# A change to a kernel

A Trainium2 kernel in raw Bass. Each change is traced through the code before it is run; then its result is given, and at the end why.

## The kernel

This version passes the check below. Parts that the changes do not touch are left out, as marked.

~~~python
from contextlib import ExitStack
import concourse.bass as bass
from concourse import mybir
ALU = mybir.AluOpType
ACT = mybir.ActivationFunctionType
F32 = mybir.dt.float32
BF16 = mybir.dt.bfloat16
I32 = mybir.dt.int32
AX = mybir.AxisListType.X
DVE = (mybir.EngineType.DVE,)
PE = (mybir.EngineType.PE,)
SP = (mybir.EngineType.SP,)
P = 128
U = 5
# ... lines 15 to 17 left out
def gps_layer(nc, x, src, dst, edge_weight, gnn_W, gnn_b, Wq, Wk, Wv, Wm, W1, W2, g1, b1, g2, b2,
              gate_w, gate_b, ew1, ew2, ew3, out):
    N, C = x.shape
    KC = C // P
    NT = -(-N // P)
    LAST = N - (NT - 1) * P
    TURNS = NT // U
    E = src.shape[0]
    GE = 25
    EP = N // GE
    NG = E // (EP * GE)
# ... lines 29 to 37 left out
    NE = gate_w.shape[1]
    EH = ew1.shape[2]
    EHC = EH // P
    ETILES = (2 * N + NE * (P - 1)) // P
# ... lines 42 to 53 stand in the diff
        def sem(name):
            return ctx.enter_context(nc.semaphore(name))
        xn = sb("xn", [P, NT, C])
        xnT = sb("xnT", [P, KC, NT * P])
        agg = sb("agg", [P, NT, C])
        arena = sb("arena", [P, 2 * NT * C])
        rows = [arena[:, h * NT * C:h * NT * C + GT * C].rearrange("p (t c) -> p t c", c=C) for h in range(2)]
        ident = sb("ident", [P, P])
        iota = sb("iota", [P, P])
        iota1 = sb("iota1", [P, P])
        before = sb("before", [P, P])
        after = sb("after", [P, P])
# ... lines 66 to 80 left out
        values = sb("values", [P, U, KC, P + 1])
        KV = sb("KV", [P, KC, P + 1])
        KVd = sb("KVd", [P, KC, P + HPC])
        logits = sb("logits", [P, NT, NE])
        slots = sb("slots", [P, 2, NT], I32)
        slot_parts = sb("slot_parts", [P, 2, 2, NT], I32)
        token = sb("token", [P, NT, 2])
# ... lines 88 to 93 stand in the diff
        epsc = sb("epsc", [P, 1])
# ... lines 95 to 101 stand in the diff
        bin_f = sb("bin_f", [EP, NG * GE])
        piece = sb("piece", [EP, PIECES, NG * GE], BF16)
        in_bin = sb("in_bin", [EP, BINS, GE])
        count = sb("count", [EP, 1 + BINS * GE])
# ... lines 106 to 110 left out
        place_i = sb("place_i", [EP, 3, GE], I32)
# ... lines 112 to 116 left out
        pairs = [sb(f"pairs{h}", [1, 2, STEPS], I32) for h in range(2)]
        gather_i = [sb(f"gather_i{h}", [P, GT], I32) for h in range(2)]
# ... lines 119 to 121 left out
        hot = xn[:, :, :].rearrange("p t c -> p (t c)")[:, 0:STEPS * P].rearrange("p (k c) -> p k c", c=P)
        at = [NT * C]
        def ring(width, slots_=U, start=None):
            if start is not None:
                at[0] = start
            a = arena[:, at[0]:at[0] + slots_ * width].rearrange("p (s c) -> p s c", c=width)
            at[0] += slots_ * width
            return a
        tok = ring(C)
        feat = ring(C)
        neg = ring(C)
        wide = ring(2 * C)
        assert at[0] <= 2 * NT * C
        e_xT = ring(C, 2, 0)
        e_act = ring(EH, 2)
        e_hid = ring(EH, 2)
        e_y = ring(C, 2)
        e_space = xnT[:, :, :].rearrange("p k n -> p (k n)")
        slot_size = 2 * KC * EH + EHC * C
        e_slots = [arena[:, at[0] + s * slot_size:at[0] + (s + 1) * slot_size] for s in range(WS - 1)] + [e_space[:, 0:slot_size]]
        e_w1, e_w2, e_w3 = ([a[:, b:b + n] for a in e_slots]
                            for b, n in ((0, KC * EH), (KC * EH, KC * EH), (2 * KC * EH, EHC * C)))
        assert at[0] + (WS - 1) * slot_size <= 2 * NT * C
        e_x = e_space[:, slot_size:slot_size + WS * C].rearrange("p (s c) -> p s c", c=C)
# ... lines 146 to 151 stand in the diff
        n3 = ring(C)
# ... lines 153 to 161 stand in the diff
            for s in shape:
                n *= s
            a = arena[:, r_at[0]:r_at[0] + n]
            r_at[0] += n
# ... lines 166 to 169 left out
        bank = [psum[:, i * 512:(i + 1) * 512] for i in range(8)]
# ... lines 171 to 176 left out
        edges_loaded, weights_loaded, first_weights, zero_pad = sem("edges_loaded"), sem("weights_loaded"), sem("first_weights"), sem("zero_pad")
        consts_ready, var_ready, std_ready, xn_ready, xn_stored = sem("consts_ready"), sem("var_ready"), sem("std_ready"), sem("xn_ready"), sem("xn_stored")
        x_loaded = [sem(f"x_loaded{i}") for i in range(TURNS)]
        gnn_turned, gnnT_ready = sem("gnn_turned"), sem("gnnT_ready")
        ring_tok, ring_turned, ring_feat, ring_kept = sem("ring_tok"), sem("ring_turned"), sem("ring_feat"), sem("ring_kept")
        ring_kv, ring_v, ring_kexp, ring_k = sem("ring_kv"), sem("ring_v"), sem("ring_kexp"), sem("ring_k")
        kv_summed, kvd_ready = sem("kv_summed"), sem("kvd_ready")
        counts_ready, prefix_ready, record_ready, ordered_ready, list_ready = sem("counts_ready"), sem("prefix_ready"), sem("record_ready"), sem("ordered_ready"), sem("list_ready")
        hot_ready, met, flushed, group_added = sem("hot_ready"), sem("met"), sem("flushed"), sem("group_added")
        gathered = [[sem(f"gathered{h}_{q}") for q in range(GT // GC)] for h in range(2)]
        scaled, places_ready, slot_hot_ready = sem("scaled"), sem("places_ready"), sem("slot_hot_ready")
        x_back, x_base = sem("x_back"), sem("x_base")
        ring_q, ring_qneg, ring_qexp, ring_qelu = sem("ring_q"), sem("ring_qneg"), sem("ring_qexp"), sem("ring_qelu")
        ring_att, ring_msg, ring_msgT, ring_msgT_sb = sem("ring_att"), sem("ring_msg"), sem("ring_msgT"), sem("ring_msgT_sb")
        ring_mm, ring_n1, ring_n1T, ring_n1T_sb = sem("ring_mm"), sem("ring_n1"), sem("ring_n1T"), sem("ring_n1T_sb")
        ring_h, ring_h_sb, ring_h2, ring_h2_read = sem("ring_h"), sem("ring_h_sb"), sem("ring_h2"), sem("ring_h2_read")
        ring_nbr, ring_nbrT, ring_nbrT_sb, ring_gnn, ring_gnn_sb, ring_x1 = sem("ring_nbr"), sem("ring_nbrT"), sem("ring_nbrT_sb"), sem("ring_gnn"), sem("ring_gnn_sb"), sem("ring_x1")
        ring_n3, n3_stored, ring_n3T, ring_n3T_sb, ring_gate, logits_made = sem("ring_n3"), sem("n3_stored"), sem("ring_n3T"), sem("ring_n3T_sb"), sem("ring_gate"), sem("logits_made")
        ring_var = [sem(f"ring_var{n}") for n in range(3)]
        ring_std = [sem(f"ring_std{n}") for n in range(3)]
# ... lines 197 to 209 stand in the diff
            return t + 1
        def tile_of(a, i, j):
            return a[:].rearrange("p (a b) c -> p a b c", b=U)[:, bass.ds(i, 1), j, :].rearrange("p a c -> p (a c)")
        def xnT_of(k, i, j):
            return xnT[:, k, :].rearrange("p (a b c) -> p a b c", b=U, c=P)[:, bass.ds(i, 1), j, :].rearrange("p a c -> p (a c)")
        def edges_of(a, g):
            return a.rearrange("p (g c) -> p g c", c=GE)[:, bass.ds(g, 1), :].rearrange("p g c -> p (g c)")
# ... lines 217 to 221 left out
        def _(sp):
            sp.sem_inc(n3_stored, 16)
            for i in range(TURNS - 1):
                sp.dma_start(xn[:, i * U:(i + 1) * U, :], x_tiles[:, i * U:(i + 1) * U, :]).then_inc(x_loaded[i], 16)
            sp.dma_start(xn[:, NT - U:NT - 1, :], x_tiles[:, NT - U:NT - 1, :]).then_inc(x_loaded[TURNS - 1], 16)
            sp.wait_ge(zero_pad, 1)
            sp.dma_start(xn[0:LAST, NT - 1, :], x[(NT - 1) * P:N, :]).then_inc(x_loaded[TURNS - 1], 16)
            chunks = "(k p) n -> p k n"
            for a, b in ((gnn_raw[:, :, :], gnn_W), (wkv[:, :, 0:C], Wk), (wkv[:, :, C:2 * C], Wv)):
                sp.dma_start(a, b.rearrange(chunks, p=P)).then_inc(first_weights, 16)
            for a, b in ((src_i, src), (dst_i, dst), (wgt[:, :], edge_weight)):
                sp.dma_start(a, b.rearrange("(p c) -> p c", p=EP)).then_inc(edges_loaded, 16)
            loads = [(wq[:, :, :], Wq.rearrange(chunks, p=P)), (wm[:, :, :], Wm.rearrange(chunks, p=P)),
                     (w1[:, :, :], W1.rearrange(chunks, p=P)),
                     (w2[:, :, :], W2.rearrange(chunks, p=P)), (gw[:, :, :], gate_w.rearrange(chunks, p=P)),
                     (g2r[:, :], g2.rearrange("(a c) -> a c", a=1).to_broadcast([P, C])),
                     (bias_row[:, 0, :], b2.rearrange("(a c) -> a c", a=1).to_broadcast([P, C])),
                     (bias_row[:, 1, :], gnn_b.rearrange("(a c) -> a c", a=1).to_broadcast([P, C])),
                     (gate_row[:, :], gate_b.rearrange("(a c) -> a c", a=1).to_broadcast([P, NE]))]
            for a, b in loads:
                sp.dma_start(a, b).then_inc(weights_loaded, 16)
            with nc.allow_non_contiguous_dma(reason="two short columns"):
                for k in range(KC):
                    sp.dma_start(g1c[:, k:k + 1], g1[k * P:(k + 1) * P].rearrange("(p a) -> p a", a=1)).then_inc(weights_loaded, 16)
                    sp.dma_start(b1c[:, k:k + 1], b1[k * P:(k + 1) * P].rearrange("(p a) -> p a", a=1)).then_inc(weights_loaded, 16)
            sp.wait_ge(xn_ready, TURNS)
# ... lines 248 to 253 stand in the diff
                else:
# ... lines 255 to 261 stand in the diff
                for a, tiles, rest in ((x_again, x_tiles, x), (xn_again, xn_tiles, xn_rows)):
                    sp.dma_start(a[:, 0:U - 1, :], tiles[:, i * U:i * U + U - 1, :]).then_inc(x_back, 16)
                    if i < TURNS - 1:
                        sp.dma_start(a[:, U - 1, :], tiles[:, i * U + U - 1, :]).then_inc(x_back, 16)
                    else:
                        sp.dma_start(a[0:LAST, U - 1, :], rest[(NT - 1) * P:N, :]).then_inc(x_back, 16)
                if i >= 1:
                    store_n3(i - 1)
            store_n3(TURNS - 1)
            def e_owner(q, s):
                return nc.values_load(owner[0:1, :].rearrange("p (a b) -> p a b", b=WS)[:, bass.ds(q, 1), s], engines=SP,
                                   min_val=0, max_val=NE - 1,
                                   skip_runtime_bounds_check_because="it is a minimum with NE - 1 of a count")
            def e_load_weights(e, s, kinds):
                for w, b, k in kinds:
                    sp.dma_start(w[s].rearrange("p (k n) -> p k n", k=k),
                                 b.rearrange("e (k p) n -> e p k n", p=P)[bass.ds(e, 1), :, :, :].rearrange("e p k n -> (e p) k n"))\
                        .then_inc(e_weights[s], 16)
            up, down = ((e_w1, ew1, KC), (e_w2, ew2, KC)), ((e_w3, ew3, EHC),)
            sp.wait_ge(slots_ready, 1)
            sp.wait_ge(n3_stored, 16 + 16 * TURNS + 16)
            for s in range(WS):
                if s == WS - 1:
                    sp.wait_ge(tokens_ready, 1)
                e_load_weights(e_owner(0, s), s, up + down)
            with sp.Fori(1, ETILES // WS) as q:
                for s in range(WS):
                    n = q * WS + s
                    e = e_owner(q, s)
                    sp.wait_ge(e_h2, n - WS + 3)
                    sp.nop(nofuse=True)
                    e_load_weights(e, s, up)
# ... lines 294 to 317 stand in the diff
                act.wait_ge(var_ready, i + 1)
                act.activation(x_root[:, 0, own], x_stat[:, own, 7], ACT.Sqrt, bias=epsc[:, 0:1]).then_inc(std_ready, 1)
            def slot_hot(g, part=0, parts=1):
                own = slice(part * GE // parts, (part + 1) * GE // parts)
# ... lines 322 to 324 left out
                for c in range(own.start, own.stop):
                    act.activation(in_slot[:, c, :], iota[0:EP, :], ACT.Abs, bias=place_f[:, 0, c:c + 1])
# ... lines 327 to 330 left out
            def kv_rows(i):
                act.wait_ge(xn_ready, i + 1)
                for j in range(U):
                    act.wait_ge(ring_turned, free(i * U + j))
                    act.activation(tok[:, j, :], xn[:, i * U + j, :], ACT.Copy).then_inc(ring_tok, 1)
            def kv_features(i):
                for j in range(U):
                    t = i * U + j
                    act.wait_ge(ring_turned, ready(t))
                    act.wait_ge(ring_kept, free(t))
                    act.activation(feat[:, j, :], bank[j][:, 0:C], ACT.Copy).then_inc(ring_feat, 1)
# ... lines 342 to 349 left out
            act.activation(gnnT[:, :, :], bank[5][:, :].rearrange("p (k n) -> p k n", k=KC), ACT.Copy).then_inc(gnnT_ready, 1)
            for i in range(TURNS):
                if i + 1 < TURNS:
                    kv_rows(i + 1)
                for j in range(U):
                    act.wait_ge(ring_kv, ready(i * U + j))
# ... lines 356 to 358 left out
                    act.activation(values[:, j, :, 0:P], bank[j][:, C:2 * C].rearrange("p (m c) -> p m c", m=KC), ACT.Copy).then_inc(ring_v, 1)
# ... lines 360 to 387 left out
            act.wait_ge(group_added, NG)
            def q_exp(i, j):
                act.wait_ge(ring_qneg, ready(i * U + j))
                act.nop(nofuse=True)
                act.activation(neg[:, j, :], neg[:, j, :], ACT.Exp).then_inc(ring_qexp, 1)
            def copy_out(i, j, produced, b, to, done):
                act.wait_ge(produced, ready(i * U + j))
                act.nop(nofuse=True)
                act.activation(to, bank[b][:, 0:C], ACT.Copy).then_inc(done, 1)
# ... lines 397 to 402 left out
            def std(n, i, j):
                act.wait_ge(ring_var[n], ready(i * U + j))
                act.nop(nofuse=True)
                act.activation(stat[:, n, j, 8:9], stat[:, n, j, 7:8], ACT.Sqrt, bias=epsc[:, 0:1]).then_inc(ring_std[n], 1)
            def n1_turned(i, j):
                act.wait_ge(ring_n1T, ready(i * U + j))
# ... lines 409 to 413 left out
            def hidden(i, j):
                act.wait_ge(ring_h, ready(i * U + j))
# ... lines 416 to 442 left out
            with act.Fori(1, TURNS) as i:
                dense(i, i - 1)
            for j in range(U + 1):
                if j < U:
                    std(2, TURNS - 1, j)
                if j >= 1:
                    n3_turned(TURNS - 1, j - 1)
            act.wait_ge(logits_neg, 1)
            act.activation(logits[:, :, :], logits[:, :, :], ACT.Exp).then_inc(exp_ready, 1)
            for c in range(2):
                act.wait_ge(etiles_made, c + 1)
                act.activation(numbered[:, c, :, 0, :], in_etile[:, c, :, :], ACT.Copy, scale=token[:, 0, 0:1]).then_inc(row_numbers, 1)
            act.preload_act_table(ACT.Silu)
            with act.Fori(0, ETILES // 2) as i:
                for h in range(2):
                    n = 2 * i + h
                    act.wait_ge(e_h1, n + 3)
# ... lines 460 to 480 stand in the diff
            pool.memset(ones[:, :], 1.0)
            pool.memset(zero[:, :], 0.0)
            pool.memset(ident[:, :], 0.0)
            pool.memset(before[:, :], 1.0)
            pool.memset(after[:, :], 1.0)
            pool.memset(valid[:, :], 1.0)
            pool.memset(values[:, :, :, :], 1.0)
# ... lines 488 to 491 left out
            pool.affine_select(out=ident[:, :], in_=ident[:, :], compare_op=ALU.not_equal, fill=1.0, base=0,
                               pattern=[[-1, P]], channel_multiplier=1)
            pool.affine_select(out=before[:, :], in_=before[:, :], compare_op=ALU.is_gt, fill=0.0, base=0,
                               pattern=[[1, P]], channel_multiplier=-1)
            pool.affine_select(out=after[:, :], in_=after[:, :], compare_op=ALU.is_gt, fill=0.0, base=0,
                               pattern=[[-1, P]], channel_multiplier=1)
            pool.affine_select(out=valid[:, NT - 1:NT], in_=valid[:, NT - 1:NT], compare_op=ALU.is_gt, fill=0.0, base=LAST,
                               pattern=[[0, 1]], channel_multiplier=-1)
# ... lines 500 to 506 stand in the diff
                pool.wait_ge(list_ready, g + 1)
                if not first:
                    pool.wait_ge(group_added, g - 1)
                pool.nop(nofuse=True)
                for t in range(GT):
                    pool.indirect_dma_start(rows[h][:, t, :], None, xn_rows,
                                            bass.IndirectOffsetOnAxis(ap=gather_i[h][:, t:t + 1], axis=0)).then_inc(gathered[h][t // GC], 16)
            def keep_features(i):
                for j in range(U):
                    pool.wait_ge(ring_feat, ready(i * U + j))
# ... lines 517 to 521 left out
            with pool.Fori(0, TURNS - 1) as i:
# ... lines 523 to 526 left out
            keep_features(TURNS - 1)
# ... lines 528 to 537 left out
            def base(i):
# ... lines 539 to 545 left out
                for j in range(U):
                    pool.tensor_tensor(x_again[:, j, :], x_again[:, j, :], xn_again[:, j, :], ALU.add)
                pool.drain()
                for j in range(U):
                    pool.wait_ge(ring_gnn_sb, ready(i * U + j))
                    pool.nop(nofuse=True)
                    pool.tensor_tensor(x_again[:, j, :], x_again[:, j, :], nbr[:, j, :], ALU.add).then_inc(x_base, 1)
                pool.drain()
            pool.wait_ge(group_added, NG)
            with pool.Fori(0, TURNS) as i:
                base(i)
            for c in range(2):
                pool.wait_ge(etiles_made, c + 1)
                pool.tensor_tensor(numbered[:, c, :, 1, :], in_etile[:, c, :, :],
                                   token[:, :, 1].unsqueeze(2).to_broadcast([P, NT, ETILES]), ALU.mult).then_inc(tile_numbers, 1)
            def e_gather(s):
                pool.indirect_dma_start(e_x[:, s, :], None, n3_rows, bass.IndirectOffsetOnAxis(ap=e_at[:, s:s + 1], axis=0))\
                    .then_inc(e_rows[s], 16)
            pool.wait_ge(tokens_ready, 1)
            pool.wait_ge(n3_stored, 16 + 16 * TURNS + 16)
            pool.tensor_copy(e_at[:, :], token_of[:, 0:WS])
# ... lines 567 to 578 stand in the diff
                    pool.nop(nofuse=True)
# ... lines 580 to 603 stand in the diff
                      ring_nbrT, ring_gnn, ring_n3T):
                pe.sem_inc(s, U)
            for s in (e_turned, e_h1, e_h2, e_out):
                pe.sem_inc(s, 2)
# ... lines 608 to 632 left out
            def kv_turn(i):
                for j in range(U):
                    pe.wait_ge(ring_tok, ready(i * U + j))
# ... lines 636 to 640 left out
            for i in range(TURNS):
# ... lines 642 to 648 left out
                for j in range(U):
                    pe.wait_ge(ring_feat, ready(i * U + j))
# ... lines 651 to 659 left out
                for j in range(U):
                    t = i * U + j
                    pe.wait_ge(ring_k, ready(t))
                    tokens = P if t < NT - 1 else LAST
# ... lines 664 to 705 left out
            pe.wait_ge(group_added, NG)
            def query(i, j):
                pe.wait_ge(ring_h2_read, free(i * U + j))
                pe.wait_ge(ring_kept, ready(i * U + j))
# ... lines 710 to 715 left out
            def turn_nbr(i, j):
                pe.wait_ge(ring_nbr, ready(i * U + j))
                pe.nop(nofuse=True)
                turn(j, nbr, 5 + j % 2).then_inc(ring_nbrT, 1)
            def project_nbr(i, j):
                pe.wait_ge(ring_nbrT_sb, ready(i * U + j))
# ... lines 722 to 727 left out
            def attend(i, j):
                pe.wait_ge(ring_qelu, ready(i * U + j))
# ... lines 730 to 734 left out
            def turn_msg(i, j):
                pe.wait_ge(ring_msg, ready(i * U + j))
                pe.nop(nofuse=True)
                turn(j, tok).then_inc(ring_msgT, 1)
            def merge(i, j):
                pe.wait_ge(ring_msgT_sb, ready(i * U + j))
                pe.nop(nofuse=True)
                project(j, wm, C).then_inc(ring_mm, 1)
            def turn_n1(i, j):
                pe.wait_ge(ring_n1, ready(i * U + j))
                pe.nop(nofuse=True)
                turn(j, tok).then_inc(ring_n1T, 1)
            def hidden(i, j):
                pe.wait_ge(ring_n1T_sb, ready(i * U + j))
# ... lines 749 to 755 left out
            def hidden_down(i, j):
                pe.wait_ge(ring_h_sb, ready(i * U + j))
# ... lines 758 to 762 left out
            def turn_n3(i, j):
                pe.wait_ge(ring_n3, ready(i * U + j))
                pe.nop(nofuse=True)
                turn(j, n3, 5 + j % 2).then_inc(ring_n3T, 1)
            def gate(i, j):
                pe.wait_ge(ring_n3T_sb, ready(i * U + j))
# ... lines 769 to 801 left out
            with pe.Fori(1, TURNS) as i:
                dense(i, i - 1)
            for step, j in ((turn_n3, 0), (turn_n3, 1), (gate, 0), (turn_n3, 2), (gate, 1), (turn_n3, 3), (gate, 2),
                            (turn_n3, 4), (gate, 3), (gate, 4)):
                step(TURNS - 1, j)
# ... lines 807 to 809 left out
            for c in range(2):
                for s in (places_made, row_numbers, tile_numbers):
                    pe.wait_ge(s, c + 1)
                for t in range(NT):
                    tokens = P if t < NT - 1 else LAST
                    last = pe.matmul(bank[6][:, 0:2 * ETILES], in_place[0:tokens, c, t, :],
# ... lines 816 to 821 stand in the diff
                pe.wait_ge(e_feat, n + 1)
                pe.nop(nofuse=True)
                for k in range(KC):
                    last = pe.transpose(bank[4 + h][:, k * P:(k + 1) * P], e_x[:, s, k * P:(k + 1) * P], ident[:, :])
# ... lines 826 to 838 left out
            def e_down(n, s):
                h = s % 2
                pe.wait_ge(e_hidden, n + 3)
                pe.wait_ge(e_out_sb, n + 1)
# ... lines 843 to 850 left out
            with pe.Fori(0, ETILES // WS - 1) as q:
                for s in range(WS):
                    e_up(q * WS + s + 1, q + (s + 1) // WS, (s + 1) % WS)
                    e_turn(q * WS + s + 2, q + (s + 2) // WS, (s + 2) % WS)
                    e_down(q * WS + s, s)
            q = ETILES // WS - 1
            for s in range(WS):
                if s + 1 < WS:
                    e_up(q * WS + s + 1, q, s + 1)
                if s + 2 < WS:
                    e_turn(q * WS + s + 2, q, s + 2)
                e_down(q * WS + s, s)
        @block.vector
        def _(dve):
# ... lines 865 to 871 stand in the diff
            for i in range(TURNS + 1):
                if i < TURNS:
                    dve.wait_ge(x_loaded[i], 16 if i < TURNS - 1 else 32)
                    for t in range(i * U, (i + 1) * U):
                        dve.bn_stats(x_stat[:, t, 0:6], xn[:, t, :])
# ... lines 877 to 880 left out
                if i >= 1:
# ... lines 882 to 885 left out
                    for t in range((i - 1) * U, i * U):
                        last = dve.tensor_scalar(xn[:, t, :], xn[:, t, :], x_stat[:, t, 6:7], x_root[:, 1, t:t + 1],
                                                 ALU.subtract, ALU.mult)
                    last.then_inc(xn_ready, 1)
            def count_bins(g):
                dve.tensor_tensor(in_bin[:, :, :], edges_of(bin_f[:, :], g).unsqueeze(1).to_broadcast([EP, BINS, GE]),
                                  iota[0:EP, 0:BINS].unsqueeze(2).to_broadcast([EP, BINS, GE]), ALU.is_equal)
                dve.drain()
                flat = in_bin[:, :, :].rearrange("p b c -> p (b c)")
                dve.tensor_tensor_scan(count[:, 1:1 + BINS * GE], flat, flat, 0.0, ALU.add, ALU.max).then_inc(counts_ready, 1)
            def find_places(g):
# ... lines 897 to 912 left out
                dve.tensor_scalar(place_f[:, 0, :], place_i[:, 2, :], -1.0, None, ALU.mult).then_inc(places_ready, 1)
# ... lines 914 to 943 left out
            def make_hot(h):
                for s in range(STEPS // SU):
                    own = slice(s * SU, (s + 1) * SU)
                    dve.tensor_tensor(hot[:, own, :], iota1[:, :].unsqueeze(1).to_broadcast([P, SU, P]),
                                      node[h][:, own].unsqueeze(2).to_broadcast([P, SU, P]), ALU.is_equal).then_inc(hot_ready, 1)
# ... lines 949 to 968 left out
            def keys(i):
                for j in range(U):
                    dve.wait_ge(ring_kexp, ready(i * U + j))
                    dve.scalar_tensor_tensor(wide[:, j, 0:C], bank[j][:, 0:C], 0.0, neg[:, j, :], ALU.max, ALU.add).then_inc(ring_k, 1)
# ... lines 973 to 999 left out
            dve.wait_ge(kv_summed, TURNS)
# ... lines 1001 to 1011 left out
            dve.wait_ge(ring_tok, ready(NT - 1))
# ... lines 1013 to 1019 left out
            def queries(i):
                for j in range(U + 2):
                    if j < U:
                        dve.wait_ge(ring_q, ready(i * U + j))
                        dve.nop(nofuse=True)
                        dve.tensor_scalar(neg[:, j, :], bank[j][:, 0:C], 0.0, None, ALU.min).then_inc(ring_qneg, 1)
                    if j >= 2:
                        t = j - 2
                        dve.wait_ge(ring_qexp, ready(i * U + t))
                        dve.nop(nofuse=True)
                        dve.scalar_tensor_tensor(wide[:, t, 0:C], bank[t][:, 0:C], 0.0, neg[:, t, :], ALU.max, ALU.add).then_inc(ring_qelu, 1)
            def messages(i):
                for j in range(U + 2):
# ... lines 1033 to 1046 left out
                    if j < U:
                        dve.wait_ge(ring_att, ready(i * U + j))
# ... lines 1049 to 1053 left out
            def layer_norm(n, i, produced, source, result):
                for j in range(U + 2):
                    if j < U:
                        if produced is not None:
                            dve.wait_ge(produced, ready(i * U + j))
                            dve.nop(nofuse=True)
                        dve.bn_stats(stat[:, n, j, 0:6], source(j))
                    if 1 <= j < U + 1:
                        dve.wait_ge(ring_std[n], ready(i * U + j - 1))
# ... lines 1063 to 1079 left out
            def residual(i):
                def result(j):
# ... lines 1082 to 1085 left out
                    if j >= 2:
# ... lines 1087 to 1089 left out
                        dve.scalar_tensor_tensor(tile_of(xn, i, t), tok[:, t, :], stat[:, 1, t, 9:10], x_again[:, t, :], ALU.mult, ALU.add)\
                            .then_inc(ring_x1, 1)
                return result
            def last_norm_and_gate(i):
# ... lines 1094 to 1097 left out
                x1 = lambda j: tile_of(xn, i, j)
# ... lines 1099 to 1101 left out
                dve.tensor_tensor(logits[:, :, :].rearrange("p (a b) e -> p a b e", b=U)[:, bass.ds(i, 1), :, :]
                                  .rearrange("p a b e -> p (a b) e"),
                                  bank[7][:, 0:U * NE].rearrange("p (b e) -> p b e", b=U),
                                  gate_row[:, :].unsqueeze(1).to_broadcast([P, U, NE]), ALU.add).then_inc(logits_made, 1)
# ... lines 1106 to 1128 left out
            dve.tensor_tensor(logits[:, :, :], logits[:, :, :], wide_of(top), ALU.subtract).then_inc(logits_neg, 1)
# ... lines 1130 to 1134 left out
            dve.tensor_tensor(logits[:, :, :], logits[:, :, :], wide_of(total), ALU.mult)
            dve.drain()
            for c, chosen in ((0, hot1), (1, hot2)):
                dve.tensor_reduce(gates[:, c, :], logits[:, :, :], AX, ALU.max)
                dve.drain()
                dve.tensor_tensor(cand, logits[:, :, :], wide_of(gates[:, c, :]), ALU.not_equal)
                dve.drain()
                dve.scalar_tensor_tensor(cand, cand, float(NE), iota_e, ALU.mult, ALU.add)
# ... lines 1143 to 1147 left out
                if c == 0:
                    dve.scalar_tensor_tensor(logits[:, :, :], hot1, -2.0, logits[:, :, :], ALU.mult, ALU.add)
                    dve.drain()
            dve.tensor_tensor(total, gates[:, 0, :], gates[:, 1, :], ALU.add)
            dve.drain()
            dve.reciprocal(total, total)
# ... lines 1154 to 1159 stand in the diff
            dve.tensor_tensor(cand, hot1, hot2, ALU.add)
            dve.drain()
            dve.tensor_tensor(taken, cand.rearrange(by_expert), valid[:, :].unsqueeze(1).to_broadcast([P, NE, NT]), ALU.mult)
            dve.memset(run[:, 0:1], 0.0)
            dve.drain()
            flat = taken.rearrange("p e t -> p (e t)")
            dve.tensor_tensor_scan(run[:, 1:1 + NE * NT], flat, flat, 0.0, ALU.add, ALU.max)
# ... lines 1167 to 1169 left out
            dve.tensor_tensor(tiny[:, 0, 0:NE], end, begin, ALU.subtract).then_inc(choice_counts, 1)
            dve.wait_ge(choice_prefix, 1)
            tiles_i = routing(NE, dt=I32)
            dve.tensor_scalar(tiles_i, bank[7][:, 32:32 + NE], float(P - 1), None, ALU.add)
# ... lines 1174 to 1178 left out
            dve.tensor_tensor_scan(tiny[:, 2, 0:NE], tiny[:, 1, 0:NE], tiny[:, 1, 0:NE], 0.0, ALU.add, ALU.max)
            dve.drain()
            dve.tensor_tensor(tiny[:, 3, 0:NE], tiny[:, 2, 0:NE], tiny[:, 1, 0:NE], ALU.subtract)
# ... lines 1182 to 1189 left out
            for c, chosen in ((0, hot1), (1, hot2)):
                dve.tensor_tensor(taken, spot, chosen.rearrange(by_expert), ALU.mult)
                dve.drain()
                dve.tensor_reduce(first, taken.rearrange("p e t -> p t e"), AX, ALU.add)
                dve.drain()
                dve.tensor_copy(slots[:, c, :], first)
                dve.drain()
            over = routing(ETILES, NE)
            dve.tensor_tensor(over[0:1], tiny[0:1, 2, 0:NE].unsqueeze(1).to_broadcast([1, ETILES, NE]),
                              iota[0:1, 0:ETILES].unsqueeze(2).to_broadcast([1, ETILES, NE]), ALU.is_le)
            dve.drain()
            last_of = routing(ETILES)
            dve.tensor_reduce(last_of[0:1], over[0:1], AX, ALU.add)
            dve.drain()
            dve.tensor_scalar(last_of[0:1], last_of[0:1], float(NE - 1), None, ALU.min)
# ... lines 1205 to 1207 left out
            dve.tensor_scalar(slot_parts[:, 0, :, :], slots[:, :, :], P - 1, None, ALU.bitwise_and)
            dve.tensor_scalar(slot_parts[:, 1, :, :], slots[:, :, :], 7, None, ALU.arith_shift_right)
            dve.drain()
            for part, to, n, done in ((1, in_etile, ETILES, etiles_made), (0, in_place, P, places_made)):
# ... lines 1212 to 1224 stand in the diff
                dve.nop(nofuse=True)
                dve.tensor_copy(e_xT[:, h, :], bank[4 + h][:, 0:C]).then_inc(e_feat, 1)
            def e_gated(n, h):
                dve.wait_ge(e_silu, n + 3)
                dve.wait_ge(e_h2, n + 3)
                dve.wait_ge(e_out, n + 1)
                dve.nop(nofuse=True)
                dve.tensor_tensor(e_hid[:, h, :], bank[2 + h][:, :], e_act[:, h, :], ALU.mult).then_inc(e_hidden, 1)
# ... lines 1233 to 1241 stand in the diff
            for h in range(2):
                e_gated(h + 1, 1 - h)
                e_feature(h + 2, h)
                e_result(h, None, h)
            with dve.Fori(1, ETILES // 2 - 1) as i:
                for h in range(2):
                    e_gated(2 * i + h + 1, 1 - h)
                    e_feature(2 * i + h + 2, h)
                    e_result(2 * i + h, i, h)
# ... lines 1251 to 1272 stand in the diff
_OUTS = [((3125, 256), 'float32')]
def kernel(**inputs):
    import numpy as _np
    import concourse.bacc as _bacc
# ... lines 1277 to 1280 left out
    for name in _INS:
        a = _np.ascontiguousarray(inputs[name])
        arrays[f"in_{name}_dram"] = a
        args.append(nc.dram_tensor(f"in_{name}_dram", a.shape, _mybir.dt.from_np(a.dtype), kind="ExternalInput").ap())
    for i, (shape, dtype) in enumerate(_OUTS):
        dt = _mybir.dt.from_np(_np.dtype(dtype))
        args.append(nc.dram_tensor(f"out_{i}_dram", shape, dt, kind="ExternalOutput").ap())
# ... lines 1288 to 1290 left out
~~~

## The check

Each version is built for the chip and then run in the instruction-level simulator with its race detector on. The run must end, and the outputs must be finite and agree with the reference within bounds. A version can fail by a data race, a semaphore race, a deadlock, NaN or inf, wrong values, a read of memory that it has not written, or a refusal by the build. The simulator fills memory that was never written with NaN and refuses most reads of bytes that still belong to an earlier tile.

## Change 1, to the kernel above

~~~diff
--- before.py
+++ after.py
@@ -42,12 +42,11 @@
     HD = C // HEADS
     HPC = P // HD
     WS = 4
-    DT = 6
     assert NT == U * TURNS and EP * GE * NG == E and STEPS % SU == 0 and ETILES % WS == 0
-    assert NG % 2 == 1 and (NT - 1) % DT == 0
+    assert NG % 2 == 1
     xn_rows = nc.dram_tensor("xn_rows", [N, C], F32).ap()
     n3_rows = nc.dram_tensor("n3_rows", [N, C], F32).ap()
-    expert_rows = nc.dram_tensor("expert_rows", [ETILES * P, C], F32).ap()
+    sum_rows = nc.dram_tensor("sum_rows", [N + P, C], F32).ap()
     with ExitStack() as ctx:
         def sb(name, shape, dt=F32):
             return ctx.enter_context(nc.sbuf_tensor(name, shape, dt))
@@ -88,6 +87,8 @@
         token_tile = sb("token_tile", [P, ETILES])
         token_of = sb("token_of", [P, ETILES], I32)
         e_at = sb("e_at", [P, WS], I32)
+        back_to = sb("back_to", [P, 2], I32)
+        spare_row = sb("spare_row", [P, 1])
         gates = sb("gates", [P, 2, NT])
         owner = sb("owner", [1, ETILES], I32)
         tiny = sb("tiny", [P, 8, 32])
@@ -95,7 +96,6 @@
         x_stat = sb("x_stat", [P, NT, 8])
         x_root = sb("x_root", [P, 2, NT])
         stat = sb("stat", [P, 3, U, 10])
-        s_at = sb("s_at", [P, DT, 2], I32)
         edge_i = sb("edge_i", [EP, 3, NG * GE], I32)
         src_i, dst_i, part_i = edge_i[:, 0, :], edge_i[:, 1, :], edge_i[:, 2, :]
         wgt = sb("wgt", [EP, NG * GE])
@@ -146,6 +146,12 @@
         in_place = agg[:, :, :].rearrange("p t c -> p (t c)")[:, 0:NT * P].bitcast(BF16).rearrange("p (a t s) -> p a t s", a=2, s=P)
         in_etile = e_space[:, 0:NT * ETILES].bitcast(BF16).rearrange("p (a t n) -> p a t n", a=2, n=ETILES)
         numbered = e_space[:, NT * ETILES:3 * NT * ETILES].bitcast(BF16).rearrange("p (a t b n) -> p a t b n", a=2, b=2, n=ETILES)
+        spare = values[:, :, :, :].rearrange("p u k c -> p (u k c)")
+        back_at = spare[:, 0:ETILES].bitcast(I32)
+        unused, slot_gate = spare[:, ETILES:2 * ETILES], spare[:, 2 * ETILES:3 * ETILES]
+        gate_rest = spare[:, 3 * ETILES:3 * ETILES + 2 * NT].rearrange("p (a t) -> p a t", a=2)
+        gate_piece = spare[:, 3 * ETILES + 2 * NT:3 * ETILES + 5 * NT].bitcast(BF16).rearrange("p (a n t) -> p a n t", a=2, n=3)
+        gated = arena[:, 2 * NT * C - 3 * NT * ETILES:2 * NT * C].bitcast(BF16).rearrange("p (a t b n) -> p a t b n", a=2, b=3, n=ETILES)
         x_again = ring(C, U, 0)
         nbr = ring(C)
         xn_again = ring(C)
@@ -153,9 +159,6 @@
         nbrT = ring(C, 2)
         n3T = ring(C, 2)
         assert at[0] <= NT * C
-        c_y1 = ring(C, DT, 0)
-        c_y2 = ring(C, DT)
-        c_out = ring(C, DT)
         r_at = [0]
         def routing(*shape, dt=F32):
             n = 1
@@ -197,13 +200,12 @@
         logits_neg, exp_ready, choice_counts, choice_prefix, slots_ready = sem("logits_neg"), sem("exp_ready"), sem("choice_counts"), sem("choice_prefix"), sem("slots_ready")
         etiles_made, row_numbers, tile_numbers = sem("etiles_made"), sem("row_numbers"), sem("tile_numbers")
         places_made, tokens_summed, tokens_ready = sem("places_made"), sem("tokens_summed"), sem("tokens_ready")
-        s_copied = sem("s_copied")
         e_weights = [sem(f"e_weights{s}") for s in range(WS)]
         e_rows = [sem(f"e_rows{s}") for s in range(WS)]
         e_turned, e_feat, e_h1, e_h2, e_silu, e_hidden, e_out, e_out_sb = (
             sem("e_turned"), sem("e_feat"), sem("e_h1"), sem("e_h2"), sem("e_silu"), sem("e_hidden"), sem("e_out"), sem("e_out_sb"))
-        e_stored = [sem("e_stored0"), sem("e_stored1")]
-        y_gathered, y_summed, y_stored = [sem(f"y_gathered{n}") for n in range(DT)], sem("y_summed"), [sem(f"y_stored{n}") for n in range(DT)]
+        e_added = sem("e_added")
+        x1_stored, gates_made, gates_summed, gates_ready, out_written = sem("x1_stored"), sem("gates_made"), sem("gates_summed"), sem("gates_ready"), sem("out_written")
         def ready(t):
             return t + 1 + U
         def free(t):
@@ -248,6 +250,12 @@
             sp.dma_start(xn_rows[0:(NT - 1) * P, :].rearrange("(t p) c -> p t c", p=P), xn[:, 0:NT - 1, :]).then_inc(xn_stored, 16)
             sp.dma_start(xn_rows[(NT - 1) * P:N, :], xn[0:LAST, NT - 1, :]).then_inc(xn_stored, 16)
             def store_n3(i):
+                sp.wait_ge(ring_x1, ready(i * U + U - 1))
+                if i < TURNS - 1:
+                    sp.dma_start(sum_tiles[:, i * U:(i + 1) * U, :], xn[:, i * U:(i + 1) * U, :]).then_inc(x1_stored, 16)
+                else:
+                    sp.dma_start(sum_tiles[:, i * U:NT - 1, :], xn[:, i * U:NT - 1, :]).then_inc(x1_stored, 16)
+                    sp.dma_start(sum_rows[(NT - 1) * P:N, :], xn[0:LAST, NT - 1, :]).then_inc(x1_stored, 16)
                 sp.wait_ge(ring_n3, ready(i * U + U - 1))
                 if i < TURNS - 1:
                     sp.dma_start(n3_tiles[:, i * U:(i + 1) * U, :], n3[:, :, :]).then_inc(n3_stored, 16)
@@ -255,7 +263,7 @@
                     sp.dma_start(n3_tiles[:, i * U:NT - 1, :], n3[:, 0:U - 1, :]).then_inc(n3_stored, 16)
                     sp.dma_start(n3_rows[(NT - 1) * P:N, :], n3[0:LAST, U - 1, :]).then_inc(n3_stored, 16)
             sp.wait_ge(group_added, NG)
-            xn_tiles, n3_tiles = (a[0:(NT - 1) * P, :].rearrange("(t p) c -> p t c", p=P) for a in (xn_rows, n3_rows))
+            xn_tiles, n3_tiles, sum_tiles = (a[0:(NT - 1) * P, :].rearrange("(t p) c -> p t c", p=P) for a in (xn_rows, n3_rows, sum_rows))
             for i in range(TURNS):
                 if i >= 1:
                     sp.wait_ge(ring_x1, ready(i * U - 1))
@@ -294,24 +302,20 @@
                     sp.wait_ge(e_out, n - WS + 3)
                     sp.nop(nofuse=True)
                     e_load_weights(e, s, down)
-            with sp.Fori(0, (NT - 1) // DT) as i:
-                for n in range(DT):
-                    sp.wait_ge(y_summed, i * DT + n + 1 + DT)
-                    sp.nop(nofuse=True)
-                    sp.dma_start(out[0:(NT - 1) * P, :].rearrange("(a b p) c -> a b p c", b=DT, p=P)[bass.ds(i, 1), n, :, :]
-                                 .rearrange("a p c -> (a p) c"), c_out[:, n, :]).then_inc(y_stored[n], 16)
-            sp.wait_ge(y_summed, NT + DT)
-            sp.dma_start(out[(NT - 1) * P:N, :], c_out[0:LAST, 0, :]).then_inc(y_stored[0], 16)
-            for n in range(DT):
-                sp.wait_ge(y_stored[n], 16 + 16 * (NT - 1) // DT + (16 if n == 0 else 0))
+            body = (NT - 1) * P
+            rest = "n c -> (n c)"
+            sp.wait_ge(e_added, 16 + 16 * ETILES)
+            sp.dma_start(out[0:body, :].rearrange("(p t) c -> p (t c)", p=P),
+                         sum_rows[0:body, :].rearrange("(p t) c -> p (t c)", p=P)).then_inc(out_written, 16)
+            sp.dma_start(out[body:N, :].rearrange(rest).rearrange("(a b) -> a b", a=16),
+                         sum_rows[body:N, :].rearrange(rest).rearrange("(a b) -> a b", a=16)).then_inc(out_written, 16)
+            sp.wait_ge(out_written, 32)
         @block.scalar
         def _(act):
             for s in (ring_tok, ring_feat, ring_v, ring_kexp, ring_qexp, ring_msgT_sb, ring_n1T_sb,
                       ring_h_sb, ring_nbrT_sb, ring_gnn_sb, ring_n3T_sb, *ring_std):
                 act.sem_inc(s, U)
             act.sem_inc(e_silu, 2)
-            for n in range(DT):
-                act.sem_inc(y_stored[n], 16)
             act.wait_ge(consts_ready, 1)
             def x_roots(i):
                 own = slice(i * U, (i + 1) * U)
@@ -460,21 +464,11 @@
                     act.wait_ge(e_hidden, n + 1)
                     act.nop(nofuse=True)
                     act.activation(e_act[:, h, :], bank[h][:, :], ACT.Silu).then_inc(e_silu, 1)
-            def at_slots(n, tile):
-                act.activation(s_at[:, n, :], tile, ACT.Copy).then_inc(s_copied, 1)
-            for n in range(DT):
-                at_slots(n, slots[:, :, n])
-            with act.Fori(1, (NT - 1) // DT) as i:
-                for n in range(DT):
-                    act.wait_ge(y_gathered[n], 32 * i)
-                    act.nop(nofuse=True)
-                    at_slots(n, slots[:, :, 0:NT - 1].rearrange("p c (a b) -> p c a b", b=DT)[:, :, bass.ds(i, 1), n].rearrange("p c a -> p (c a)"))
-            act.wait_ge(y_gathered[0], 32 * (NT - 1) // DT)
-            at_slots(0, slots[:, :, NT - 1])
         @block.gpsimd
         def _(pool):
             for s in (ring_kept, ring_nbr):
                 pool.sem_inc(s, U)
+            pool.sem_inc(e_added, 16)
             pool.memset(xn[:, NT - 1, :], 0.0)
             pool.drain().then_inc(zero_pad, 1)
             pool.memset(epsc[:, :], LN_EPS)
@@ -500,7 +494,8 @@
             pool.iota(iota1[:, :], [[1, P]], base=1, channel_multiplier=0, allow_small_or_imprecise_dtypes=True)
             pool.iota(iota[:, :], [[1, P]], base=0, channel_multiplier=0, allow_small_or_imprecise_dtypes=True)
             pool.iota(token[:, :, 0], [[0, NT]], base=0, channel_multiplier=1, allow_small_or_imprecise_dtypes=True)
-            pool.iota(token[:, :, 1], [[1, NT]], base=0, channel_multiplier=0, allow_small_or_imprecise_dtypes=True)
+            pool.iota(token[:, :, 1], [[1, NT]], base=1, channel_multiplier=0, allow_small_or_imprecise_dtypes=True)
+            pool.iota(spare_row[:, :], [[0, 1]], base=N + P, channel_multiplier=1, allow_small_or_imprecise_dtypes=True)
             pool.iota(boundary[:, :], [[P, STEPS]], base=0, channel_multiplier=-P, allow_small_or_imprecise_dtypes=True)
             pool.drain().then_inc(consts_ready, 1)
             def gather(g, h, first):
@@ -567,12 +562,17 @@
             pool.drain()
             for s in range(WS):
                 e_gather(s)
-            def e_store(q, s):
+            pool.wait_ge(x1_stored, 16 * TURNS + 16)
+            def e_add(q, s):
                 h = s % 2
+                pool.wait_ge(e_added, 16 * WS * q + 16 * s + 16)
+                pool.nop(nofuse=True)
+                pool.tensor_copy(back_to[:, h:h + 1], back_at[:, :].rearrange("p (a b) -> p a b", b=WS)[:, bass.ds(q, 1), s])
+                pool.drain()
                 pool.wait_ge(e_out_sb, q * WS + s + 3)
                 pool.nop(nofuse=True)
-                pool.dma_start(expert_rows.rearrange("(a b p) c -> a b p c", b=WS, p=P)[bass.ds(q, 1), s, :, :]
-                               .rearrange("a p c -> (a p) c"), e_y[:, h, :]).then_inc(e_stored[h], 16)
+                pool.indirect_dma_start(sum_rows, bass.IndirectOffsetOnAxis(ap=back_to[:, h:h + 1], axis=0), e_y[:, h, :], None,
+                                        compute_op=ALU.add).then_inc(e_added, 16)
             with pool.Fori(0, ETILES // WS - 1) as q:
                 for s in range(WS):
                     pool.wait_ge(e_turned, q * WS + s + 3)
@@ -580,24 +580,9 @@
                     pool.tensor_copy(e_at[:, s:s + 1], token_of[:, :].rearrange("p (a b) -> p a b", b=WS)[:, bass.ds(q + 1, 1), s])
                     pool.drain()
                     e_gather(s)
-                    e_store(q, s)
+                    e_add(q, s)
             for s in range(WS):
-                e_store(ETILES // WS - 1, s)
-            def collect(n, rows_n):
-                for c, y in ((0, c_y1), (1, c_y2)):
-                    pool.indirect_dma_start(y[0:rows_n, n, :], None, expert_rows,
-                                            bass.IndirectOffsetOnAxis(ap=s_at[0:rows_n, n, c:c + 1], axis=0)).then_inc(y_gathered[n], 16)
-            for h in range(2):
-                pool.wait_ge(e_stored[h], 16 * ETILES // 2)
-            with pool.Fori(0, (NT - 1) // DT) as i:
-                for n in range(DT):
-                    pool.wait_ge(s_copied, i * DT + n + 1)
-                    pool.wait_ge(y_summed, i * DT + n + 1)
-                    pool.nop(nofuse=True)
-                    collect(n, P)
-            pool.wait_ge(s_copied, NT)
-            pool.wait_ge(y_summed, NT)
-            collect(0, LAST)
+                e_add(ETILES // WS - 1, s)
         @block.tensor
         def _(pe):
             for s in (ring_turned, ring_kv, ring_q, ring_att, ring_msgT, ring_mm, ring_n1T, ring_h, ring_h2,
@@ -816,6 +801,14 @@
                                      numbered[0:tokens, c, t, :, :].rearrange("p b n -> p (b n)"),
                                      start=(c == 0 and t == 0), stop=(c == 1 and t == NT - 1))
             last.then_inc(tokens_summed, 1)
+            for c in range(2):
+                pe.wait_ge(gates_made, 3 * c + 3)
+                for t in range(NT):
+                    tokens = P if t < NT - 1 else LAST
+                    last = pe.matmul(bank[7][:, 64:64 + 3 * ETILES], in_place[0:tokens, c, t, :],
+                                     gated[0:tokens, c, t, :, :].rearrange("p b n -> p (b n)"),
+                                     start=(c == 0 and t == 0), stop=(c == 1 and t == NT - 1))
+            last.then_inc(gates_summed, 1)
             def e_turn(n, q, s):
                 h = s % 2
                 pe.wait_ge(e_rows[s], 16 * q + 16)
@@ -865,7 +858,6 @@
             for s in (ring_k, ring_qneg, ring_qelu, ring_msg, ring_n1, ring_h2_read, ring_x1, ring_n3, *ring_var):
                 dve.sem_inc(s, U)
             dve.sem_inc(logits_made, 1)
-            dve.sem_inc(y_summed, DT)
             dve.sem_inc(flushed, BANKS)
             for s in (e_feat, e_hidden, e_out_sb):
                 dve.sem_inc(s, 2)
@@ -1154,6 +1146,14 @@
             dve.drain()
             for c in range(2):
                 dve.tensor_tensor(gates[:, c, :], gates[:, c, :], total, ALU.mult)
+            dve.drain()
+            dve.tensor_copy(gate_rest[:, :, :], gates[:, :, :])
+            for n in range(3):
+                dve.drain()
+                dve.tensor_copy(gate_piece[:, :, n, :], gate_rest[:, :, :])
+                if n < 2:
+                    dve.drain()
+                    dve.tensor_tensor(gate_rest[:, :, :], gate_rest[:, :, :], gate_piece[:, :, n, :], ALU.subtract)
             taken = routing(NE, NT)
             run = routing(1 + NE * NT)
             by_expert = "p t e -> p e t"
@@ -1212,13 +1212,30 @@
                 for c in range(2):
                     dve.tensor_tensor(to[:, c, :, :], slot_parts[:, part, c, :].unsqueeze(2).to_broadcast([P, NT, n]),
                                       iota[:, 0:n].unsqueeze(1).to_broadcast([P, NT, n]), ALU.is_equal).then_inc(done, 1)
+            def gated_slots(c):
+                for n in range(3):
+                    dve.tensor_tensor(gated[:, c, :, n, :], in_etile[:, c, :, :],
+                                      gate_piece[:, c, n, :].unsqueeze(2).to_broadcast([P, NT, ETILES]), ALU.mult).then_inc(gates_made, 1)
+            dve.drain()
+            gated_slots(0)
             dve.wait_ge(tokens_summed, 1)
-            dve.tensor_copy(token_tile[:, :], bank[6][:, ETILES:2 * ETILES])
-            dve.drain()
-            dve.scalar_tensor_tensor(token_of[:, :], token_tile[:, :], float(P), bank[6][:, 0:ETILES], ALU.mult, ALU.add)
+            dve.tensor_scalar(token_tile[:, :], bank[6][:, ETILES:2 * ETILES], -1.0, None, ALU.add)
+            dve.drain()
+            dve.scalar_tensor_tensor(token_tile[:, :], token_tile[:, :], float(P), bank[6][:, 0:ETILES], ALU.mult, ALU.add)
+            dve.drain()
+            dve.tensor_scalar(token_of[:, :], token_tile[:, :], 0.0, None, ALU.max)
             dve.drain().then_inc(tokens_ready, 1)
-            def dense_of(a, i, n):
-                return a[:, 0:NT - 1, :].rearrange("p (a b) c -> p a b c", b=DT)[:, bass.ds(i, 1), n, :].rearrange("p a c -> p (a c)")
+            gated_slots(1)
+            dve.tensor_scalar(unused[:, :], token_tile[:, :], 0.0, None, ALU.is_lt)
+            dve.drain()
+            dve.scalar_tensor_tensor(back_at[:, :], unused[:, :], spare_row[:, 0:1], token_tile[:, :], ALU.mult, ALU.add)
+            dve.wait_ge(gates_summed, 1)
+            summed = bank[7][:, 64:64 + 3 * ETILES].rearrange("p (b n) -> p b n", b=3)
+            dve.tensor_copy(slot_gate[:, :], summed[:, 2, :])
+            for n in (1, 0):
+                dve.drain()
+                dve.tensor_tensor(slot_gate[:, :], summed[:, n, :], slot_gate[:, :], ALU.add)
+            dve.drain()
             def e_feature(n, h):
                 dve.wait_ge(e_turned, n + 3)
                 dve.wait_ge(e_h2, n + 1)
@@ -1233,9 +1250,11 @@
             def e_result(n, n_half, h):
                 dve.wait_ge(e_out, n + 3)
                 if n_half is not None:
-                    dve.wait_ge(e_stored[h], 16 * n_half)
+                    dve.wait_ge(e_added, 32 * n_half + 16 * h)
                 dve.nop(nofuse=True)
-                dve.tensor_copy(e_y[:, h, :], bank[6 + h][:, 0:C]).then_inc(e_out_sb, 1)
+                gate_of = (slot_gate[:, n:n + 1] if isinstance(n, int) else
+                           slot_gate[:, :].rearrange("p (a b) -> p a b", b=2)[:, bass.ds(n_half, 1), h])
+                dve.tensor_scalar(e_y[:, h, :], bank[6 + h][:, 0:C], gate_of, None, ALU.mult).then_inc(e_out_sb, 1)
             e_feature(0, 0)
             e_gated(0, 0)
             e_feature(1, 1)
@@ -1251,22 +1270,6 @@
             e_gated(ETILES - 1, 1)
             e_result(ETILES - 2, ETILES // 2 - 1, 0)
             e_result(ETILES - 1, ETILES // 2 - 1, 1)
-            def combine(n, rows_n, x1, g_1, g_2):
-                dve.scalar_tensor_tensor(c_out[0:rows_n, n, :], c_y1[0:rows_n, n, :], g_1, x1, ALU.mult, ALU.add)
-                dve.drain()
-                dve.scalar_tensor_tensor(c_out[0:rows_n, n, :], c_y2[0:rows_n, n, :], g_2, c_out[0:rows_n, n, :], ALU.mult, ALU.add)\
-                    .then_inc(y_summed, 1)
-            def gate_of(c, i, n):
-                return gates[:, c, 0:NT - 1].rearrange("p (a b) -> p a b", b=DT)[:, bass.ds(i, 1), n]
-            with dve.Fori(0, (NT - 1) // DT) as i:
-                for n in range(DT):
-                    dve.wait_ge(y_gathered[n], 32 * i + 32)
-                    dve.wait_ge(y_stored[n], 16 * i + 16)
-                    dve.nop(nofuse=True)
-                    combine(n, P, dense_of(xn, i, n), gate_of(0, i, n), gate_of(1, i, n))
-            dve.wait_ge(y_gathered[0], 32 * ((NT - 1) // DT) + 32)
-            dve.wait_ge(y_stored[0], 16 * (NT - 1) // DT + 16)
-            combine(0, LAST, xn[0:LAST, NT - 1, :], gates[0:LAST, 0, NT - 1:NT], gates[0:LAST, 1, NT - 1:NT])
 _INS = ['x', 'src', 'dst', 'edge_weight', 'L0_gnn_W', 'L0_gnn_b', 'L0_mix_Wq', 'L0_mix_Wk', 'L0_mix_Wv', 'L0_mix_Wm',
         'L0_mix_W1', 'L0_mix_W2', 'L0_mix_g1', 'L0_mix_b1', 'L0_mix_g2', 'L0_mix_b2', 'L0_ffn_gate_w', 'L0_ffn_gate_b',
         'L0_ffn_w1', 'L0_ffn_w2', 'L0_ffn_w3']
~~~

### Trace

1. Hunks in order.
 - Setup: DT and expert_rows go; `sum_rows` [N + P, C] arrives.
 - New SBUF: `back_to`, `spare_row`. `s_at` goes.
 - Views of `values`: `back_at`, `unused`, `slot_gate`, `gate_rest`, `gate_piece`. View of the arena's tail: `gated`.
 - c_y1, c_y2 and c_out go.
 - Semaphores: e_stored, y_* and s_copied go; `e_added`, `x1_stored`, `gates_made`, `gates_summed`, `gates_ready`, `out_written` arrive.
 - SP: x1 goes to sum_rows, and sum_rows is copied to out at the end.
 - ACT: slot copies go.
 - Pool: e_add accumulates into sum_rows; tile numbers start at 1.
 - PE: gate matmuls into bank 7.
 - DVE: gate pieces, gated_slots, back_at, slot_gate, scaling in e_result; combine goes.

2. Sizes. The output is (3125, 256), so N = 3125, C = 256, KC = 2. With U = 5, NT = 25, TURNS = 5 and LAST = 53. `act.activation(e_act[:, h, :], bank[h][:, :], ACT.Silu)` equates EH with a bank's 512 columns, so EHC = 4. NE comes from left-out inputs; NE = 8 gives ETILES = 56, a multiple of WS, and 56 is used as the working value.

3. x1 stores. Do the waits add up? Four turns add 16 each and the last turn adds 32, so x1_stored ends at 96. Pool waits `16 * TURNS + 16` = 96. Each store waits `ring_x1` for its turn's last tile, which DVE raises on the write of xn. That closes with the Pool wait before the first e_add.

4. e_added. Pool starts it at 16. Add 0 waits 16, add 1 waits 32, add 30 (q = 7, s = 2) waits 496, add 55 waits 896. Each add is therefore issued only after every earlier one has landed in full, which meets the Trainium skill's DMA page on accumulating DMAs, where an accumulate must wait for the earlier one's semaphore. e_result for n = 2·n_half + h waits 16n, meaning adds 0 to n − 2 are done, so e_y[h] is free. back_to[h] was last read by add n − 2, also done. SP's final wait is 16 + 896 = 912, the exact total. No cycle appears.

5. Indices. For a used slot, bank 6 gives row p and tile + 1, at most 25, exact in bf16; subtracting 1 and scaling by 128 gives the token. For an unused slot it gives −128 + 0; `unused` is 1 and spare_row is 3253 + p, so back_at is 3125 + p, inside sum_rows' 3253 rows and unique within a DMA. token_of is clamped to 0, so its gather is legal. Its gate sum is 0, so it adds a zero.

6. Are spare rows 3125 to 3252 written first? The printed stores cover only rows 0 to 3124, and the accumulate reads its destination. Those rows hold the fill when they are first added to. They never reach out, whose copies stop at N. This remains a second suspicion, of type E or G, met at an e_add.

7. `values` views. They end at 3·56 + 5·25 = 293 of 5·2·129 = 1290 floats. DVE waits `kv_summed` long before, which covers the last KV use. gate_piece takes 75 floats, or 150 bf16, equal to 2·3·25. The drains separate the dependent steps. Closed.

8. Bank 7. Gate matmuls cover columns 64 to 231, within one bank. DVE's choice_prefix read comes before gates_made, and e_down cannot write bank 7 until e_hidden, which DVE raises after it reads `summed`. Closed.

9. `gated` in the arena. Its range is `2 * NT * C - 3 * NT * ETILES` = 12800 − 4200 = 8600 to 12800. What else lives there? From `ring(C, 2, 0)`: e_xT is 0–512, e_act 512–1536, e_hid 1536–2560, e_y 2560–3072. slot_size is 2·2·512 + 4·256 = 3072, so e_slots are 3072–6144, 6144–9216 and 9216–12288. Slots 1 and 2 overlap gated by 616 and 3072 floats. The half c = 0 is 8600–10700 and c = 1 is 10700–12800.

10. Who orders the weight loads against gated? SP does `sp.wait_ge(slots_ready, 1)`, `sp.wait_ge(n3_stored, ...)`, and only for `if s == WS - 1` waits tokens_ready. Slots 1 and 2 are thus loaded with no wait on gates_made or gates_summed. The line raising slots_ready is left out; every DVE line from gated_slots onward is printed and none raises it. So on the printed waits, weight DMAs write 6144–12288 while DVE writes gated and PE reads it. Moreover, SP must pass slot 0 to 2 before slot 3, and nothing there names the gate work. A changed overlap is not covered by the old waits, since numbered and in_etile stood in e_space.

11. Does the argument need slots_ready's place? A second place settles it from printed lines. in_etile is `e_space[:, 0:NT * ETILES]` = 0–1400, with c = 1 at 700–1400. Slot 3 is `e_space[:, 0:slot_size]` = 0–3072, whose e_w1 part is 0–1024 and second up matrix 1024–2048. SP loads slot 3 after tokens_ready reaches 1. DVE raises it at `dve.drain().then_inc(tokens_ready, 1)` and then runs `gated_slots(1)`, which reads in_etile[:, 1]. The DMA write and that read are unordered. Previously in_etile's last reads were over by then.

12. Does anything printed close either? `gates_ready` is declared, but no printed line increments it or waits on it; SP and the Pool gather use only tokens_ready. e_x at 3072–4096 does not reach in_etile, and numbered there has been consumed by tokens_summed, so the gather is sound.

13. Output copies. 3072 rows view as 128 × 6144, and 53·256 = 13568 splits into 16 × 848. SP reads after all adds landed, and those follow the x1 stores. Closed.

14. Weighing. Slots 1 and 2 against gated, and slot 3 against in_etile, are overlaps with no ordering, so the race detector should meet them before the first e_add. The possible damage is weights overwriting gated data, or gated data overwriting weights. The unwritten spare rows come later, and wrong values would be a consequence. The forecast is a data race between the expert weight DMAs and the gate work.

Verdict before the run: it fails with a data race (chance of passing: 5 in 100).

### Result

The version failed with a data race.

~~~text
RaceCondition: Single-core race (core 0)
WRITE(arena) without proper synchronization with prior op WRITE(arena) that updates e_weights1 to 32, but this WRITE only waited on e_weights1 >= 0. The prior op is SDMA packets on HWDGE queue of SP (qSPDynamicHW) engines 0,1,2,3,4,5,6,7,8,9,10,11,12,13,14,15 (#63 on engine 0).
Prior Instruction I-149 :  SP DMACopy out=[dt.float32@arena_set+7168:[[12800, 128], [512, 2], [1, 512]], R64[SP_bcreg0_lo:SP_bcreg0_hi]] in=[dt.float32@in_L0_ffn_w2_dram_set:R[SP_tmp_146][[512, 128], [65536, 2], [1, 512]], R64[SP_bcreg0_lo:SP_bcreg0_hi]] queue=qSPDynamicHW mode=Copy oob_is_err=True cce_op=AluOpType.bypass single_packet=False ant_dge_precooked=True  update:S[e_weights1]+=16
Current Instruction I-12752 : DVE TensorTensor out=[dt.bfloat16@arena_set+16000:[[25600, 128], [192, 25], [1, 64]]] in=[dt.bfloat16@xnT_set:[[12800, 128], [1, 1600]], dt.bfloat16@values_set+484:[[2580, 128], [1, 25], [0, 64]]] op=AluOpType.mult  update:S[gates_made]++1
~~~

## Trying a fix

Step 10 found it: I-149 is slot 1's ew2 load, floats 7168–8191; I-12752 writes gated from 8000, so ETILES is 64. Missing is DVE's gates_ready release to SP, also covering step 11's slot 3. Pool's back_at read before e_out_sb lacks it too.

~~~diff
--- before.py
+++ after.py
@@ -290,6 +290,6 @@
             sp.wait_ge(n3_stored, 16 + 16 * TURNS + 16)
             for s in range(WS):
-                if s == WS - 1:
-                    sp.wait_ge(tokens_ready, 1)
+                if s == 1:
+                    sp.wait_ge(gates_ready, 1)
                 e_load_weights(e_owner(0, s), s, up + down)
             with sp.Fori(1, ETILES // WS) as q:
@@ -564,4 +564,5 @@
                 e_gather(s)
             pool.wait_ge(x1_stored, 16 * TURNS + 16)
+            pool.wait_ge(gates_ready, 1)
             def e_add(q, s):
                 h = s % 2
@@ -1236,5 +1237,5 @@
                 dve.drain()
                 dve.tensor_tensor(slot_gate[:, :], summed[:, n, :], slot_gate[:, :], ALU.add)
-            dve.drain()
+            dve.drain().then_inc(gates_ready, 1)
             def e_feature(n, h):
                 dve.wait_ge(e_turned, n + 3)
~~~

The final gate drain follows gates_summed, the last in_etile read and the back_at write, so one release orders slots 1 to 3 and Pool's index copies. The gate work needs neither expert weights nor adds, so no cycle appears. Slot 0 lies below gated. The main remaining risk is the first accumulate into sum_rows rows 3125 to 3252, which no printed line writes; that read may be refused. Chance of passing: 60 in 100.

The patched version stopped with an error in the simulator.

~~~text
RuntimeError: Attempt to update semaphore #211 e_added in software dma but it must start at 0 and instead its value is 16
~~~

### A second try, on top of the first

The run shows no race now; a fault the first one hid stops it. The message says e_added stands at 16 when a software DMA first updates it. `pool.sem_inc(e_added, 16)` put it there; Pool's accumulating DMA is the updater, and the Trainium skill's DMA page requires zero at first DMA use. The old pre-increments of this size fed y_stored, on SP's queue. Without it, 64 adds end at 1024, and e_result n, needing adds 0 to n − 2, waits 16(n − 1). Moving e_add's unchanged wait behind its DMA still finishes each add before the next and needs no wait for zero. SP also gives step 6's spare rows 3125 to 3252 a first write, storing a finite tile there, making x1_stored 4·16 + 48 = 112.

~~~diff
--- before.py
+++ after.py
@@ -257,4 +257,5 @@
                     sp.dma_start(sum_tiles[:, i * U:NT - 1, :], xn[:, i * U:NT - 1, :]).then_inc(x1_stored, 16)
                     sp.dma_start(sum_rows[(NT - 1) * P:N, :], xn[0:LAST, NT - 1, :]).then_inc(x1_stored, 16)
+                    sp.dma_start(sum_rows[N:N + P, :], xn[:, 0, :]).then_inc(x1_stored, 16)
                 sp.wait_ge(ring_n3, ready(i * U + U - 1))
                 if i < TURNS - 1:
@@ -305,5 +306,5 @@
             body = (NT - 1) * P
             rest = "n c -> (n c)"
-            sp.wait_ge(e_added, 16 + 16 * ETILES)
+            sp.wait_ge(e_added, 16 * ETILES)
             sp.dma_start(out[0:body, :].rearrange("(p t) c -> p (t c)", p=P),
                          sum_rows[0:body, :].rearrange("(p t) c -> p (t c)", p=P)).then_inc(out_written, 16)
@@ -469,5 +470,4 @@
             for s in (ring_kept, ring_nbr):
                 pool.sem_inc(s, U)
-            pool.sem_inc(e_added, 16)
             pool.memset(xn[:, NT - 1, :], 0.0)
             pool.drain().then_inc(zero_pad, 1)
@@ -563,10 +563,8 @@
             for s in range(WS):
                 e_gather(s)
-            pool.wait_ge(x1_stored, 16 * TURNS + 16)
+            pool.wait_ge(x1_stored, 16 * TURNS + 32)
             pool.wait_ge(gates_ready, 1)
             def e_add(q, s):
                 h = s % 2
-                pool.wait_ge(e_added, 16 * WS * q + 16 * s + 16)
-                pool.nop(nofuse=True)
                 pool.tensor_copy(back_to[:, h:h + 1], back_at[:, :].rearrange("p (a b) -> p a b", b=WS)[:, bass.ds(q, 1), s])
                 pool.drain()
@@ -575,4 +573,6 @@
                 pool.indirect_dma_start(sum_rows, bass.IndirectOffsetOnAxis(ap=back_to[:, h:h + 1], axis=0), e_y[:, h, :], None,
                                         compute_op=ALU.add).then_inc(e_added, 16)
+                pool.wait_ge(e_added, 16 * WS * q + 16 * s + 16)
+                pool.nop(nofuse=True)
             with pool.Fori(0, ETILES // WS - 1) as q:
                 for s in range(WS):
@@ -1252,5 +1252,5 @@
                 dve.wait_ge(e_out, n + 3)
                 if n_half is not None:
-                    dve.wait_ge(e_added, 32 * n_half + 16 * h)
+                    dve.wait_ge(e_added, 32 * n_half + 16 * h - 16)
                 dve.nop(nofuse=True)
                 gate_of = (slot_gate[:, n:n + 1] if isinstance(n, int) else
~~~

The counter now starts at zero, and every wait has lost exactly the 16 that it counted from the pre-increment. Pool waits for its own add, which depends on nothing later, so no cycle appears. The spare rows start finite, receive zeros and never reach out. The remaining risk is a further fault in the accumulating scatter or its left-out surroundings, or an ordering that the detector has not yet reached. Chance of passing: 71 in 100.

The patched version passed the check.

The run confirms the three repairs together; it was not run on a chip. The patch cures the race but gives up an add's overlap with Pool's next index copy and gather. Leaving the wait in front of the DMA with its count lowered by 16, and guarding the first add's wait for 0, is another form that would keep it. The spare-row store was never tested alone.

"every wait has lost exactly the 16": `e_add`'s wait kept its count. "The old pre-increments of this size fed y_stored": `n3_stored` gets one too.

## Why change 1 failed

Two writes to the same bytes need an order, which a wait on either side can give. The message reports that DVE's write did not wait for the weight load's `e_weights1`, and on the printed lines SP's load did not wait for the gate work either; the patch adds the second wait. Before the change the printed DVE code made no gate products in the arena beside the prefetched slots, and `tokens_ready` followed the last reads of `in_etile`.

The second fault breaks the rule that the second try names. The simulator refused the software DMA for it; it did not refuse SP's DMAs on `n3_stored`, which also starts at 16.

The race can do harm on a chip. The architecture page calls unsynchronised access to the same memory a real hazard. In the reported order, gate products overwrite weights that PE reads later.

The trace in hindsight. The forecast was right. Steps 9 and 10 decided it.

Step 2's "ETILES = 56" is false: it is 64, which needs NE = 16. The following numbers change:
- Step 4: the final add is 63 and waits 1024, and "16 + 896 = 912" is 1040 (1024 in the patched version, which has no pre-increment).
- Step 7: "293" is 317.
- Step 8: "64 to 231" is 64 to 255.
- Step 9: "8600 to 12800" is 8000 to 12800, "616" is 1216, and the halves are 8000–10400 and 10400–12800.
- Step 11: "0–1400" is 0–1600, and "700–1400" is 800–1600.

Step 4 read "Pool starts it at 16" and checked the counts, but missed that this start is itself a fault for a software DMA.

Step 10 left the place of `slots_ready` open; the message shows the overlap was reached. Step 11's second fault is closed in the patched version by SP's wait for `gates_ready` before slot 1.

Step 12 noticed the idle `gates_ready` but missed Pool's unordered read of `back_at`, which the patched version guards. Step 7's "Closed" is therefore false for `back_at`, because DVE's drains do not order Pool's read.

As to step 6's suspicion, the patched version writes the spare rows first, and neither failing run reported a read of them.

To carry over. When a change puts a new view over shared memory, or adds a read after an old release, compute its range against every other tenant, prefetched weight slots included, and find the wait that orders each overlapping pair. When a semaphore passes to a software DMA, start it at 0.
